# A change to a kernel

A Trainium2 kernel in Tile for eight cores. Each change is traced through the code before it is run; then its result is given, and at the end why.

## The inputs

From the reference program:

~~~python
kernel_name = 'mk_rec_standalone_d1_rec_eca47e'
def setup_float32(seed: int = 0):
    np.random.seed(seed)
    _w = jnp.asarray
    def _rec_inputs():
        import jax
        import jax.numpy as jnp
        _rk = jax.random.key(0)
        r_x = -0.000520686 + 1.00062 * jax.random.normal(jax.random.fold_in(_rk, 1), (4096, 32, 16), jnp.float32)
        return r_x
    r_x = _rec_inputs()
    def _L0_rec_setup():
        import jax, jax.numpy as jnp
        import numpy as np
        EPS = 1e-05
        ROWS, FIELDS, EMB = (4096, 32, 16)
        def _batchnorm(h, gamma, beta):
            mean = jnp.mean(h, axis=(0, 2), keepdims=True)
            var = jnp.var(h, axis=(0, 2), keepdims=True)
            return (h - mean) * jax.lax.rsqrt(var + EPS) * gamma[None, :, None] + beta[None, :, None]
        def _cin_layer(out, x, W, b, gamma, beta):
            r, _, e = x.shape
            h = jnp.einsum('rne,rfe->rnfe', out, x).reshape(r, -1, e)
            h = jnp.einsum('rce,oc->roe', h, W) + b[None, :, None]
            return _batchnorm(h, gamma, beta)
        key = jax.random.key(0)
        k = jax.random.split(key, 5)
        x = jax.random.normal(k[0], (ROWS, FIELDS, EMB), dtype=jnp.float32)
        W1 = jax.random.normal(k[1], (128, 1024), dtype=jnp.float32) * (1.0 / np.sqrt(1024))
        b1 = jax.random.normal(k[2], (128,), dtype=jnp.float32) * 0.01
        W2 = jax.random.normal(k[3], (128, 2048), dtype=jnp.float32) * (1.0 / np.sqrt(2048))
        b2 = jax.random.normal(k[4], (128,), dtype=jnp.float32) * 0.01
        g1 = jnp.ones((128,), jnp.float32)
        beta1 = jnp.zeros((128,), jnp.float32)
        g2 = jnp.ones((128,), jnp.float32)
        beta2 = jnp.zeros((128,), jnp.float32)
        return {'x': x, 'W1': W1, 'b1': b1, 'g1': g1, 'beta1': beta1, 'W2': W2, 'b2': b2, 'g2': g2, 'beta2': beta2}
    _L0_rec_all = _L0_rec_setup()
    _L0_rec_in = {k: v for k, v in _L0_rec_all.items() if k in ('W1', 'b1', 'g1', 'beta1', 'W2', 'b2', 'g2', 'beta2', )}
    del _L0_rec_all
    return {
        "r_x": r_x,
        "L0_rec_W1": _L0_rec_in["W1"],
        "L0_rec_b1": _L0_rec_in["b1"],
        "L0_rec_g1": _L0_rec_in["g1"],
        "L0_rec_beta1": _L0_rec_in["beta1"],
        "L0_rec_W2": _L0_rec_in["W2"],
        "L0_rec_b2": _L0_rec_in["b2"],
        "L0_rec_g2": _L0_rec_in["g2"],
        "L0_rec_beta2": _L0_rec_in["beta2"],
    }
def setup_inputs():
    return {k: jnp.asarray(v).astype(jnp.bfloat16) for k, v in setup_float32(0).items()}
~~~

## The kernel

This version passes the check below.

~~~python
from concourse import mybir
import concourse.bass as bass
MARKS = (0, 1, 2, 3, 8, 12, 16)
GROUPS = [(0, 1, 3), (0, 4, 3), (1, 4, 3), (2, 4, 3), (4, 5, 1), (3, 4, 3)]
POOL_GROUP = 5
ALL = [list(range(8))]
EPS = 1e-5
NTOK = 65536.0
def input_shard_spec():
    return {"r_x": (("core_a", "core_b", "hbm"), None, None)}
def kernel(tc, ins, outs):
    nc = tc.nc
    bf, f32 = mybir.dt.bfloat16, mybir.dt.float32
    A = mybir.ActivationFunctionType
    O = mybir.AluOpType
    X = mybir.AxisListType.X
    E = mybir.EngineType
    x, out = ins["r_x"], outs[0]
    diffs = set([0])
    for i, j, n in GROUPS:
        for k in range(n):
            d = (MARKS[j + k] - MARKS[i]) % 32
            diffs.add(min(d, 32 - d))
    assert diffs == set(range(17))
    with (
        tc.sbuf_pool(name="cst", bufs=1) as cp,
        tc.sbuf_pool(name="wrk", bufs=1) as wp,
        tc.tile_pool(name="dr", bufs=1, space=bass.MemoryType.DRAM) as dp,
        tc.psum_pool(name="ps", bufs=1) as pp,
        tc.manual_schedule(engines={E.PE, E.DVE, E.Activation, E.Pool, E.SP}),
    ):
        early = tc.sbuf_pool(name="early", bufs=1)
        ep = early.__enter__()
        cnt = [0]
        def psum(shape, dtype, bank):
            cnt[0] += 1
            return pp.tile(shape, dtype, name=f"ps{cnt[0]}", offset=2048 * bank)
        wz = cp.tile([128, 256], bf, name="wz")
        nc.vector.memset(wz[:], 0.0)
        def keep_warm(n, bank):
            pz = psum([128, 256], f32, bank)
            for _ in range(n):
                nc.tensor.matmul(pz[:], lhsT=wz[:, 0:128], rhs=wz[:], start=True, stop=True)
        xs = ep.tile([128, 4, 32, 16], bf, name="xs")
        xv = x.rearrange("(p a) f e -> p a (f e)", a=4)
        w1 = ep.tile([128, 1024], bf, name="w1")
        w2 = ep.tile([128, 2048], bf, name="w2")
        nc.sync.dma_start(out=xs[:, 0].rearrange("p f e -> p (f e)"), in_=xv[:, 0])
        nc.scalar.dma_start(out=w1[:], in_=ins["L0_rec_W1"][:, :])
        nc.scalar.dma_start(out=w2[:], in_=ins["L0_rec_W2"][:, :])
        nc.sync.dma_start(out=xs[:, 1:4].rearrange("p a f e -> p a (f e)"), in_=xv[:, 1:4])
        warm = cp.tile([128, 1], f32, name="warm")
        nc.vector.memset(warm[:], 1.0)
        nc.scalar.activation(out=warm[:], in_=warm[:], func=A.Sqrt)
        ident = cp.tile([128, 128], bf, name="ident")
        nc.gpsimd.memset(ident[:], 1.0)
        nc.gpsimd.affine_select(out=ident[:], in_=ident[:], compare_op=O.is_equal, fill=0.0, base=0,
                                pattern=[[-1, 128]], channel_multiplier=1)
        perm = ep.tile([128, 6, 4, 32], bf, name="perm")
        idq = ident[:].rearrange("p (q f) -> p q f", q=4)
        for n_, m in enumerate(MARKS[1:]):
            nc.vector.tensor_copy(out=perm[:, n_, :, 0 : 32 - m], in_=idq[:, :, m:32])
            nc.vector.tensor_copy(out=perm[:, n_, :, 32 - m : 32], in_=idq[:, :, 0:m])
        gb_raw = cp.tile([128, 4], bf, name="gb_raw")
        for k, nm in enumerate(("g1", "beta1", "g2", "beta2")):
            nc.sync.dma_start(out=gb_raw[:, k : k + 1], in_=ins["L0_rec_" + nm][:].unsqueeze(1))
        e16 = cp.tile([64, 128], f32, name="e16")
        nc.gpsimd.memset(e16[:], 0.0)
        for i in range(4):
            nc.gpsimd.affine_select(out=e16[:], in_=e16[:], compare_op=O.not_equal, fill=1.0, base=-16 * i,
                                    pattern=[[-1, 16], [0, 8]], channel_multiplier=1)
        mask4 = cp.tile([64, 4], f32, name="mask4")
        nc.gpsimd.memset(mask4[:], 1.0)
        nc.gpsimd.affine_select(out=mask4[:], in_=mask4[:], compare_op=O.is_ge, fill=0.0, base=0,
                                pattern=[[-16, 4]], channel_multiplier=1)
        nc.gpsimd.affine_select(out=mask4[:], in_=mask4[:], compare_op=O.is_ge, fill=0.0, base=15,
                                pattern=[[16, 4]], channel_multiplier=-1)
        m1 = cp.tile([8, 128], bf, name="m1")
        nc.gpsimd.memset(m1[:], 1.0)
        nc.gpsimd.affine_select(out=m1[:], in_=m1[:], compare_op=O.is_equal, fill=0.0, base=0,
                                pattern=[[0, 16], [1, 8]], channel_multiplier=-1)
        m2 = cp.tile([8, 4, 4, 4, 8], bf, name="m2")
        m2f = m2[:].rearrange("b j q g h -> b (j q g h)")
        nc.gpsimd.memset(m2[:], 0.0)
        for j in range(4):
            nc.gpsimd.memset(m2[:, j, :, j, :], -1.0 / NTOK)
        nc.gpsimd.affine_select(out=m2f, in_=m2f, compare_op=O.is_equal, fill=0.0, base=0,
                                pattern=[[0, 64], [1, 8]], channel_multiplier=-1)
        we = ep.tile([128, 48, 48], bf, name="we")
        w1v = w1[:].rearrange("o (u v) -> o u v", u=32)
        def wdiag(u0, v0):
            return bass.AP(we.tensor, 48 * u0 + v0, [list(we.ap[0]), [49, 32]])
        wslot, pairs = {}, [None] * 17
        n0 = 1
        for g, (i, j, n) in enumerate(GROUPS):
            for k in range(n):
                half = (MARKS[j + k] - MARKS[i]) % 32 == 16
                wslot[g, k] = 16 if half else n0
                pairs[wslot[g, k]] = (MARKS[i], MARKS[j + k])
                n0 += not half
        pairs[0] = (0, 0)
        rt = [ep.tile([128, 6, 512], bf, name=f"rt{a}") for a in range(4)]
        xt = cp.tile([128, 4, 512], bf, name="xt")
        w1t = cp.tile([128, 17, 128], bf, name="w1t")
        def xpose(dst, a):
            for k in range(4):
                for q in range(4):
                    nc.tensor.transpose(dst[32 * q : 32 * q + 32, 128 * k : 128 * k + 128], xs[:, a, :, 4 * k + q], ident[:])
        def rotmm(a, n, bank):
            t = psum([128, 512], f32, bank)
            nc.tensor.matmul(t[:], lhsT=perm[:, n].rearrange("p q f -> p (q f)"), rhs=xt[:, a], start=True, stop=True)
            return rt[a][:, n], t[:]
        psq0 = ep.tile([128, 1, 512], bf, name="psq0")
        keep_warm(10, 5)
        px = [psum([128, 1024], bf, b) for b in (7, 6)]
        xpose(px[0][:, 0:512], 0)
        nc.vector.tensor_copy(out=xt[:, 0], in_=px[0][:, 0:512])
        rots = [rotmm(0, n, n) for n in range(3)]
        xpose(px[1][:, 0:512], 1)
        rots.append(rotmm(0, 3, 3))
        nc.scalar.copy(out=rots[0][0], in_=rots[0][1])
        nc.scalar.copy(out=rots[1][0], in_=rots[1][1])
        rots.append(rotmm(0, 4, 0))
        nc.scalar.copy(out=rots[2][0], in_=rots[2][1])
        rots.append(rotmm(0, 5, 1))
        nc.vector.tensor_copy(out=we[:, 0:32, 0:32], in_=w1v)
        nc.vector.tensor_copy(out=we[:, 0:32, 32:48], in_=we[:, 0:32, 0:16])
        nc.vector.tensor_copy(out=we[:, 32:48], in_=we[:, 0:16])
        nc.vector.tensor_copy(out=xt[:, 1], in_=px[1][:, 0:512])
        xpose(px[1][:, 512:1024], 2)
        nc.vector.tensor_copy(out=xt[:, 2], in_=px[1][:, 512:1024])
        nc.scalar.copy(out=rots[3][0], in_=rots[3][1])
        xpose(px[0][:, 512:1024], 3)
        nc.scalar.copy(out=rots[4][0], in_=rots[4][1])
        xd1 = [None] + [dp.tile([4, 64, 512], bf, name=f"xd1_{a}") for a in range(1, 4)]
        xd2 = [dp.tile([32, 4, 512], bf, name=f"xd2_{a}") for a in range(4)]
        def spread(a):
            for h in range(2):
                nc.sync.dma_start(out=xd1[a][:, 32 * h : 32 * h + 32], in_=xt[:, a])
        def rotate(a):
            nc.sync.dma_start(out=rt[a][:, 0:3], in_=bass.AP(xd1[a].tensor, 512, [[64 * 512, 4], [512, 32], [1, 1536]]))
            for m in (4, 5, 6):
                nc.sync.dma_start(out=rt[a][:, m - 1], in_=xd1[a][:, MARKS[m] : MARKS[m] + 32])
        def xsrc(a, j):
            s = xd2[a][8 * j : 8 * j + 8]
            return s.rearrange("f q t -> f (q t)").unsqueeze(0).to_broadcast([16, 8, 2048])
        for b in range(4):
            pw = psum([128, 4, 128], f32, (4, 5, 6, 4)[b])
            for d in range(4 * b, 4 * b + 4):
                u, v = pairs[d]
                for n_, w_ in enumerate([(u, v), (v, u)] if d else [(0, 0)]):
                    for q in range(4):
                        nc.tensor.matmul(pw[32 * q : 32 * q + 32, d % 4], lhsT=wdiag(*w_), rhs=ident[:],
                                         start=n_ == 0, stop=n_ == (d > 0))
            nc.scalar.copy(out=w1t[:, 4 * b : 4 * b + 4], in_=pw[:])
            if b == 0:
                pw = psum([128, 128], bf, 2)
                for q in range(4):
                    nc.tensor.transpose(pw[32 * q : 32 * q + 32], wdiag(*pairs[16]), ident[:])
                nc.scalar.copy(out=w1t[:, 16], in_=pw[:])
                nc.scalar.activation(out=psq0[:, 0], in_=xt[:, 0], func=A.Square)
            if b == 3:
                nc.scalar.copy(out=xt[:, 3], in_=px[0][:, 512:1024])
        spread(1)
        spread(2)
        rotate(1)
        spread(3)
        rotate(2)
        rotate(3)
        stp = [[cp.tile([128, 10], f32, name=f"stp{l}{k}") for k in range(2)] for l in range(2)]
        for l in range(2):
            nc.gpsimd.memset(stp[l][0][:], 0.0)
            nc.gpsimd.memset(stp[l][1][:], 0.0)
            nc.gpsimd.memset(stp[l][1][:, 7:8], EPS / 8.0)
        gb = cp.tile([128, 4], f32, name="gb")
        nc.gpsimd.tensor_copy(out=gb[:], in_=gb_raw[:])
        bn = cp.tile([128, 2], f32, name="bn")
        for l in range(2):
            nc.gpsimd.tensor_scalar(out=bn[:, l : l + 1], in0=gb[:, 2 * l + 1 : 2 * l + 2], scalar1=NTOK, scalar2=None, op0=O.mult)
        b16 = cp.tile([128, 2], f32, name="b16")
        for l in range(2):
            nc.gpsimd.tensor_scalar(out=b16[:, l : l + 1], in0=gb[:, 2 * l + 1 : 2 * l + 2], scalar1=16.0, scalar2=None, op0=O.mult)
        bm = cp.tile([64, 4], f32, name="bm")
        nc.gpsimd.tensor_scalar(out=bm[:], in0=mask4[:], scalar1=bn[0:64, 0:1], scalar2=None, op0=O.mult)
        zs = {}
        def newz(l, a):
            zs[l, a] = wp.tile([128, 2048], bf, name="z", tag="z", bufs=5)
            return zs[l, a]
        def esum(z, dst, lo):
            t = wp.tile([128, 1024], bf, name="tree", tag="tree", bufs=1)
            nc.vector.tensor_tensor(out=t[lo:], in0=z[lo:, 0:1024], in1=z[lo:, 1024:2048], op=O.add)
            nc.vector.tensor_tensor(out=t[lo:, 0:512], in0=t[lo:, 0:512], in1=t[lo:, 512:1024], op=O.add)
            nc.vector.tensor_tensor(out=t[lo:, 0:256], in0=t[lo:, 0:256], in1=t[lo:, 256:512], op=O.add)
            nc.vector.tensor_tensor(out=dst, in0=t[lo:, 0:128], in1=t[lo:, 128:256], op=O.add)
        def src(a, m, n):
            return rt[a][:, m - 1 : m - 1 + n] if m else xt[:, a : a + 1]
        def sq(a):
            p = ep.tile([128, 1, 512], bf, name="psq", tag="psq", bufs=2)
            nc.scalar.activation(out=p[:, 0], in_=src(a, 0, 1)[:, 0], func=A.Square)
            return p
        def prod(a, g):
            i, j, n = GROUPS[g]
            eng = nc.gpsimd if g == POOL_GROUP else nc.vector
            p = ep.tile([128, 3, 512], bf, name="p1", tag="p1", bufs=7)
            in0 = src(a, i, 1)
            eng.tensor_tensor(out=p[:, 0:n], in0=in0.to_broadcast([128, n, 512]) if n > 1 else in0,
                              in1=src(a, j, n), op=O.mult)
            return p
        def l1mm(acc, p, d, k, first, last):
            for q in range(4):
                s = slice(32 * q, 32 * q + 32)
                nc.tensor.matmul(acc[q], lhsT=w1t[s, d, :], rhs=p[s, k, :],
                                 start=first, stop=last)
        hx, xx = {}, {}
        def load_x(a, j):
            xx[a, j] = wp.tile([128, 2048], bf, name="xx", tag="xx", bufs=8)
            nc.sync.dma_start(out=xx[a, j][:], in_=xsrc(a, j))
        def load_h(a, i):
            hx[a, i] = wp.tile([128, 2048], bf, name="hx", tag="hx", bufs=8)
            nc.sync.dma_start(out=hx[a, i][:],
                              in_=zs[0, a][16 * i : 16 * i + 16, :].unsqueeze(1).to_broadcast([16, 8, 2048]))
        def load_xh(a, part=slice(0, 8)):
            for f, n in (((load_x, 0), (load_h, 0), (load_x, 1), (load_x, 2), (load_x, 3),
                          (load_h, 1), (load_h, 2), (load_h, 3))[part]):
                f(a, n)
        sqs = {0: psq0}
        for a in range(4):
            bank = 4 * (a % 2)
            if a < 3:
                acc = psum([128, 2048], f32, bank)
                accq = [acc[:, 512 * q : 512 * q + 512] for q in range(4)]
            else:
                acc3 = [psum([128, 512], f32, bank + q) for q in range(4)]
                accq = [t[:] for t in acc3]
            ps = {0: prod(a, 0)}
            if a == 0:
                nc.vector.tensor_copy(out=rots[5][0], in_=rots[5][1])
            ps[POOL_GROUP] = prod(a, POOL_GROUP)
            for g in range(1, 5):
                ps[g] = prod(a, g)
            l1mm(accq, sqs[a], 0, 0, True, False)
            for g in range(6):
                for k in range(GROUPS[g][2]):
                    l1mm(accq, ps[g], wslot[g, k], k, False, g == 5 and k == 2)
            if a < 3:
                sqs[a + 1] = sq(a + 1)
                z = newz(0, a)
                nc.scalar.activation(out=z[:], in_=acc[:], func=A.Identity, accum_out=stp[0][0][:, a : a + 1])
                nc.scalar.activation(out=acc[:], in_=acc[:], func=A.Square, scale=1.0 / 256.0,
                                     accum_out=stp[0][1][:, a : a + 1])
        for a in range(4):
            nc.sync.dma_start(out=xd2[a][:].rearrange("f q t -> q f t"), in_=xt[:, a])
        load_xh(0, slice(0, 6))
        w2p = cp.tile([128, 4, 4, 128], bf, name="w2p")
        for i in range(4):
            nc.gpsimd.tensor_copy(out=w2p[:, i].rearrange("o j (n f) -> o j n f", n=16),
                                  in_=w2[:, 512 * i : 512 * i + 512].rearrange("o (n j f) -> o j n f", n=16, j=4))
        early.__exit__(None, None, None)
        late = tc.tile_pool(name="late", bufs=1, reuse_waits="tile")
        lp = late.__enter__()
        P2 = {}
        def prod2(a, c):
            P2[a, c] = lp.tile([128, 2048], bf, name="p2", tag="p2", bufs=16)
            eng = nc.gpsimd if c % 4 == 3 and (a, c) not in ((0, 3), (3, 11), (3, 15)) else nc.vector
            eng.tensor_tensor(out=P2[a, c][:], in0=hx[a, c // 4][:], in1=xx[a, c % 4][:], op=O.mult)
        prod2(0, 0)
        prod2(0, 1)
        def bank_sum(l, t, z, lo, col):
            n = t.shape[1]
            nc.vector.tensor_scalar(out=z[:, lo : lo + n], in0=t[:], scalar1=1.0, scalar2=0.0,
                                    op0=O.mult, op1=O.add, accum_out=stp[l][0][:, col : col + 1])
        def bank_sq(l, t, col):
            n = t.shape[1]
            junk = cp.tile([128, 512], bf, name="junk", tag="junk", bufs=2)
            nc.scalar.activation(out=junk[:, 0:n], in_=t[:], func=A.Square, scale=1.0 / 256.0,
                                 accum_out=stp[l][1][:, col : col + 1])
        z = newz(0, 3)
        pw2 = psum([128, 4, 4, 128], bf, 0)
        for i in range(4):
            for j in range(4):
                nc.tensor.transpose(pw2[:, i, j], w2p[:, i, j], ident[:])
        psel = psum([128, 512], f32, 2)
        nc.tensor.matmul(psel[:], lhsT=m1[:], rhs=m2f, start=True, stop=True)
        sel = cp.tile([128, 4, 128], bf, name="sel")
        for q in range(4):
            bank_sum(0, acc3[q], z, 512 * q, 3 + q)
            bank_sq(0, acc3[(q + 2) % 4], 3 + (q + 2) % 4)
        w2t = cp.tile([128, 4, 4, 128], bf, name="w2t")
        nc.scalar.copy(out=w2t[:].rearrange("p i j o -> p (i j o)"), in_=pw2[:].rearrange("p i j o -> p (i j o)"))
        pd = psum([128, 512], f32, 3)
        for a in range(4):
            for b in range(16):
                nc.tensor.matmul(pd[64:128, 128 * a : 128 * a + 128], lhsT=ident[:, 64:128],
                                 rhs=zs[0, a][:, 128 * b : 128 * b + 128], start=b == 0, stop=b == 15)
        def gather(dst, src_, l):
            with tc.collective(replica_groups=ALL, shared_outs=[dst[:]], sems=1) as cc:
                (recv,) = cc.sems
                n = cc.remote_dma_broadcast_einops(dst[:], src_[:], remote_sem=recv, repeat="R p f -> S p R f")
                cc.wait_inc(recv, n, acquire=[dst[:]])
        def stats_out(l):
            st = cp.tile([128, 2], f32, name=f"st{l}")
            for k in range(2):
                nc.vector.tensor_reduce(out=st[:, k : k + 1], in_=stp[l][k][:], op=O.add, axis=X)
            sta = cp.tile([128, 8, 2], f32, name=f"sta{l}")
            gather(sta, st, l)
            return sta
        def stats_in(l, sta):
            tot = cp.tile([128, 2], f32, name=f"tot{l}")
            nc.vector.tensor_reduce(out=tot[:], in_=sta[:].rearrange("p r k -> p k r"), op=O.add, axis=X)
            v = cp.tile([128, 2], f32, name=f"v{l}")
            nc.vector.scalar_tensor_tensor(out=v[:, 0:1], in0=tot[:, 0:1], scalar=1.0 / NTOK / NTOK, in1=tot[:, 0:1],
                                           op0=O.mult, op1=O.mult)
            nc.vector.tensor_scalar(out=v[:, 0:1], in0=tot[:, 1:2], scalar1=v[:, 0:1], scalar2=EPS,
                                    op0=O.subtract, op1=O.max)
            nc.scalar.activation(out=v[:, 0:1], in_=v[:, 0:1], func=A.Sqrt)
            nc.vector.reciprocal(out=v[:, 1:2], in_=v[:, 0:1])
            return tot, v[:, 1:2]
        def affine(l, tot, rstd, lo):
            ab = cp.tile([128, 3], f32, name=f"ab{l}")
            p = slice(lo, 128)
            nc.vector.tensor_scalar(out=ab[p, 2:3], in0=tot[p, 0:1], scalar1=-16.0 / NTOK, scalar2=None, op0=O.mult)
            nc.vector.tensor_scalar(out=ab[p, 0:1], in0=rstd[p], scalar1=gb[p, 2 * l : 2 * l + 1], scalar2=None, op0=O.mult)
            nc.vector.scalar_tensor_tensor(out=ab[p, 1:2], in0=ab[p, 2:3], scalar=ab[p, 0:1], in1=b16[p, l : l + 1],
                                           op0=O.mult, op1=O.add)
            return ab
        sta = stats_out(0)
        prod2(0, 2)
        tot, rstd = stats_in(0, sta)
        gate = dp.tile([128, 16], f32, name="gate")
        nc.sync.dma_start(out=gate[:], in_=sta[:].rearrange("p r k -> p (r k)"))
        load_xh(0, slice(6, 8))
        load_xh(1)
        sn4 = cp.tile([64, 2, 4], f32, name="sn4")
        nc.vector.tensor_scalar(out=sn4[:, 0], in0=mask4[:], scalar1=rstd[0:64], scalar2=gb[0:64, 0:1], op0=O.mult, op1=O.mult)
        pe_ = psum([128, 8], f32, 1)
        nc.tensor.matmul(pe_[:, 0:4], lhsT=e16[:], rhs=sn4[:, 0], start=True, stop=True)
        nc.vector.scalar_tensor_tensor(out=sn4[:, 1], in0=sn4[:, 0], scalar=tot[0:64, 0:1], in1=bm[:], op0=O.mult, op1=O.subtract)
        pe2 = psum([128, 8], f32, 0)
        nc.tensor.matmul(pe2[:, 0:4], lhsT=e16[:], rhs=sn4[:, 1], start=True, stop=True)
        sc = cp.tile([128, 2, 4], f32, name="sc")
        w2s = cp.tile([128, 4, 4, 128], bf, name="w2s")
        w2n = cp.tile([128, 4, 4, 128], bf, name="w2n")
        for i in range(4):
            nc.vector.tensor_scalar(out=w2s[:, i], in0=w2t[:, i], scalar1=pe_[:, i : i + 1], scalar2=None, op0=O.mult)
        nc.scalar.copy(out=sc[:, 1], in_=pe2[:, 0:4])
        for i in range(4):
            nc.scalar.activation(out=w2n[:, i], in_=w2t[:, i], func=A.Copy, scale=sc[:, 1, i : i + 1])
        nc.scalar.copy(out=sel[:].rearrange("p j f -> p (j f)"), in_=psel[:])
        load_xh(2)
        load_xh(3)
        for c in range(3, 8):
            prod2(0, c)
        t1 = affine(0, tot, rstd, 64)
        for c in range(8, 16):
            prod2(0, c)
        vt = cp.tile([128, 128], bf, name="vt")
        d2a = cp.tile([128, 384], bf, name="d2a")
        d2b = cp.tile([128, 128], bf, name="d2b")
        def linear(accq, a, start, stop):
            for q in range(4):
                s = slice(32 * q, 32 * q + 32)
                nc.tensor.matmul(accq[q], lhsT=vt[s, :], rhs=xt[s, a, :], start=start, stop=stop)
        def chunk(accq, a, c, q, start, stop):
            nc.tensor.matmul(accq[q], lhsT=w2s[:, c // 4, c % 4, :],
                             rhs=P2[a, c][:, 512 * q : 512 * q + 512], start=start, stop=stop)
        def evac2(acc, a):
            z = newz(1, a)
            nc.scalar.activation(out=z[:], in_=acc[:], func=A.Identity, accum_out=stp[1][0][:, a : a + 1])
            nc.scalar.activation(out=acc[:], in_=acc[:], func=A.Square, scale=1.0 / 256.0,
                                 accum_out=stp[1][1][:, a : a + 1])
        y1 = cp.tile([128, 512], bf, name="y1")
        nc.scalar.activation(out=y1[64:128], in_=pd[64:128], func=A.Identity, scale=t1[64:128, 0:1], bias=t1[64:128, 1:2])
        snd1 = cp.tile([128, 256], bf, name="snd1")
        acc = psum([128, 2048], f32, 4)
        accq = [acc[:, 512 * q : 512 * q + 512] for q in range(4)]
        for c in range(16):
            for q in range(4):
                chunk(accq, 0, c, q, c == 0, False)
            if c == 9:
                pv = psum([128, 128], f32, 1)
                for k in range(16):
                    nc.tensor.matmul(pv[:], lhsT=sel[:, k % 4, :], rhs=w2n[:, k // 4, k % 4, :], start=k == 0, stop=k == 15)
                nc.scalar.copy(out=vt[:], in_=pv[:])
                py = psum([128, 256], bf, 0)
                for b in range(4):
                    nc.tensor.transpose(py[:, 64 * b : 64 * b + 64], y1[64:128, 128 * b : 128 * b + 128], ident[64:128, 64:128])
                nc.scalar.copy(out=snd1[:], in_=py[:])
        linear(accq, 0, False, True)
        evac2(acc, 0)
        for c in range(16):
            prod2(1, c)
        rcv1 = lp.tile([128, 8, 256], bf, name="rcv1")
        rA = lp.tile([128, 8, 384], bf, name="rA")
        rB = lp.tile([128, 8, 128], bf, name="rB")
        ot = lp.tile([128, 8, 4, 192], bf, name="ot")
        ov = out.rearrange("(r p a) c -> p r (a c)", r=8, p=128)
        for a in range(1, 4):
            if a < 3:
                acc = psum([128, 2048], f32, 4 * ((a + 1) % 2))
                accq = [acc[:, 512 * q : 512 * q + 512] for q in range(4)]
            else:
                units = [(0, 512), (512, 512), (1024, 512), (1536, 256), (1792, 128), (1920, 128)]
                acc3 = [psum([128, n], f32, b) for b, (lo, n) in enumerate(units)]
                accq = [t[:] for t in acc3]
            if a < 3:
                linear(accq, a, True, False)
            else:
                def unit_linear(us):
                    for u in us:
                        lo, n = units[u]
                        p = slice(lo // 512 * 32, lo // 512 * 32 + 32)
                        nc.tensor.matmul(accq[u], lhsT=vt[p, :], rhs=xt[p, 3, lo % 512 : lo % 512 + n], start=True, stop=False)
                unit_linear(range(4))
            if a < 3:
                for c in range(16):
                    for q in range(4):
                        chunk(accq, a, c, q, False, c == 15)
                evac2(acc, a)
                for c in range(16):
                    if c == 6:
                        esum(zs[1, a - 1], d2a[:, 128 * (a - 1) : 128 * a], 0)
                    prod2(a + 1, c)
                if a == 1:
                    gather(rcv1, snd1, 0)
                    nc.gpsimd.tensor_copy(out=ot[:, :, :, 0:64], in_=rcv1[:].rearrange("p r (a c) -> p r a c", a=4))
            else:
                esum(zs[1, 2], d2a[:, 256:384], 0)
                gather(rA, d2a, 1)
                z = newz(1, 3)
                t = wp.tile([128, 1024], bf, name="tree", tag="tree", bufs=1)
                for u, (lo, n) in enumerate(units):
                    if u == 2:
                        unit_linear((4, 5))
                    if u != 1:
                        for c in range(16):
                            for v in (0, 1) if u == 0 else (u,):
                                lo, n = units[v]
                                nc.tensor.matmul(accq[v], lhsT=w2s[:, c // 4, c % 4, :], rhs=P2[3, c][:, lo : lo + n],
                                                 start=False, stop=c == 15)
                    lo, n = units[u]
                    bank_sum(1, acc3[u], z, lo, 3 + u)
                    bank_sq(1, acc3[u], (3, 4, 5, 6, 8, 9)[u])
                    if u == 5:
                        sta = stats_out(1)
                    w = n
                    d = z[:, lo : lo + n]
                    while w > 128:
                        w //= 2
                        e = t[:, 512 - w : 512]
                        nc.vector.tensor_tensor(out=e, in0=d[:, 0:w], in1=d[:, w : 2 * w], op=O.add)
                        d = e
                    if u == 0:
                        nc.vector.tensor_copy(out=t[:, 0:128], in_=d)
                    else:
                        nc.vector.tensor_tensor(out=d2b[:] if u == 5 else t[:, 0:128], in0=t[:, 0:128], in1=d, op=O.add)
        gather(rB, d2b, 2)
        tot, rstd = stats_in(1, sta)
        s2 = affine(1, tot, rstd, 0)
        bank = 0
        for r in range(8):
            for lo, hi in ((0, 2), (2, 4)) if r == 0 else ((0, 4),):
                ha = min(hi, 3)
                nc.vector.tensor_scalar(out=rA[:, r, 128 * lo : 128 * ha], in0=rA[:, r, 128 * lo : 128 * ha],
                                        scalar1=s2[:, 0:1], scalar2=s2[:, 1:2], op0=O.mult, op1=O.add)
                if hi == 4:
                    nc.vector.tensor_scalar(out=rB[:, r], in0=rB[:, r], scalar1=s2[:, 0:1], scalar2=s2[:, 1:2], op0=O.mult, op1=O.add)
                pt = psum([128, 4, 128], bf, 4 + bank % 4)
                bank += 1
                for a in range(lo, hi):
                    nc.tensor.transpose(pt[:, a], rA[:, r, 128 * a : 128 * a + 128] if a < 3 else rB[:, r], ident[:])
                nc.scalar.copy(out=ot[:, r, lo:hi, 64:192], in_=pt[:, lo:hi])
                nc.sync.dma_start(out=ov[:, r, 192 * lo : 192 * hi], in_=ot[:, r, lo:hi].rearrange("p a c -> p (a c)"))
        late.__exit__(None, None, None)
~~~

## The check

Each version is built for the chip and then run in the instruction-level simulator with its race detector on. The run must end, and the outputs must be finite and agree with the reference within bounds. A version can fail by a data race, a semaphore race, a deadlock, NaN or inf, wrong values, a read of memory that it has not written, or a refusal by the build. The simulator fills memory that was never written with NaN and refuses most reads of bytes that still belong to an earlier tile. Tile gives a tile its slot at its first write; tiles of one tag take their slots in the order in which the code first writes them, while other ready work may be reordered; a deadlock over slots is found when the kernel is built.

## Change 1, to the kernel above

~~~diff
--- before.py
+++ after.py
@@ -35,10 +35,10 @@
         def psum(shape, dtype, bank):
             cnt[0] += 1
             return pp.tile(shape, dtype, name=f"ps{cnt[0]}", offset=2048 * bank)
-        wz = cp.tile([128, 256], bf, name="wz")
+        wz = ep.tile([128, 512], bf, name="wz")
         nc.vector.memset(wz[:], 0.0)
         def keep_warm(n, bank):
-            pz = psum([128, 256], f32, bank)
+            pz = psum([128, 512], f32, bank)
             for _ in range(n):
                 nc.tensor.matmul(pz[:], lhsT=wz[:, 0:128], rhs=wz[:], start=True, stop=True)
         xs = ep.tile([128, 4, 32, 16], bf, name="xs")
@@ -111,7 +111,7 @@
             nc.tensor.matmul(t[:], lhsT=perm[:, n].rearrange("p q f -> p (q f)"), rhs=xt[:, a], start=True, stop=True)
             return rt[a][:, n], t[:]
         psq0 = ep.tile([128, 1, 512], bf, name="psq0")
-        keep_warm(10, 5)
+        keep_warm(5, 5)
         px = [psum([128, 1024], bf, b) for b in (7, 6)]
         xpose(px[0][:, 0:512], 0)
         nc.vector.tensor_copy(out=xt[:, 0], in_=px[0][:, 0:512])
@@ -130,7 +130,6 @@
         xpose(px[1][:, 512:1024], 2)
         nc.vector.tensor_copy(out=xt[:, 2], in_=px[1][:, 512:1024])
         nc.scalar.copy(out=rots[3][0], in_=rots[3][1])
-        xpose(px[0][:, 512:1024], 3)
         nc.scalar.copy(out=rots[4][0], in_=rots[4][1])
         xd1 = [None] + [dp.tile([4, 64, 512], bf, name=f"xd1_{a}") for a in range(1, 4)]
         xd2 = [dp.tile([32, 4, 512], bf, name=f"xd2_{a}") for a in range(4)]
@@ -159,8 +158,36 @@
                     nc.tensor.transpose(pw[32 * q : 32 * q + 32], wdiag(*pairs[16]), ident[:])
                 nc.scalar.copy(out=w1t[:, 16], in_=pw[:])
                 nc.scalar.activation(out=psq0[:, 0], in_=xt[:, 0], func=A.Square)
-            if b == 3:
-                nc.scalar.copy(out=xt[:, 3], in_=px[0][:, 512:1024])
+        def write2(a):
+            nc.sync.dma_start(out=xd2[a][:].rearrange("f q t -> q f t"), in_=xt[:, a])
+        def rest_of_x():
+            xpose(px[0][:, 512:1024], 3)
+            nc.scalar.copy(out=xt[:, 3], in_=px[0][:, 512:1024])
+            spread(3)
+            rotate(2)
+            rotate(3)
+        spread(1)
+        spread(2)
+        rotate(1)
+        write2(0)
+        def xsrc(a, j):
+            s = xd2[a][8 * j : 8 * j + 8]
+            return s.rearrange("f q t -> f (q t)").unsqueeze(0).to_broadcast([16, 8, 2048])
+        for b in range(4):
+            pw = psum([128, 4, 128], f32, (4, 5, 6, 4)[b])
+            for d in range(4 * b, 4 * b + 4):
+                u, v = pairs[d]
+                for n_, w_ in enumerate([(u, v), (v, u)] if d else [(0, 0)]):
+                    for q in range(4):
+                        nc.tensor.matmul(pw[32 * q : 32 * q + 32, d % 4], lhsT=wdiag(*w_), rhs=ident[:],
+                                         start=n_ == 0, stop=n_ == (d > 0))
+            nc.scalar.copy(out=w1t[:, 4 * b : 4 * b + 4], in_=pw[:])
+            if b == 0:
+                pw = psum([128, 128], bf, 2)
+                for q in range(4):
+                    nc.tensor.transpose(pw[32 * q : 32 * q + 32], wdiag(*pairs[16]), ident[:])
+                nc.scalar.copy(out=w1t[:, 16], in_=pw[:])
+                nc.scalar.activation(out=psq0[:, 0], in_=xt[:, 0], func=A.Square)
         spread(1)
         spread(2)
         rotate(1)
@@ -242,14 +269,14 @@
             for g in range(6):
                 for k in range(GROUPS[g][2]):
                     l1mm(accq, ps[g], wslot[g, k], k, False, g == 5 and k == 2)
+                if (a, g) == (0, 0):
+                    rest_of_x()
             if a < 3:
                 sqs[a + 1] = sq(a + 1)
                 z = newz(0, a)
                 nc.scalar.activation(out=z[:], in_=acc[:], func=A.Identity, accum_out=stp[0][0][:, a : a + 1])
                 nc.scalar.activation(out=acc[:], in_=acc[:], func=A.Square, scale=1.0 / 256.0,
                                      accum_out=stp[0][1][:, a : a + 1])
-        for a in range(4):
-            nc.sync.dma_start(out=xd2[a][:].rearrange("f q t -> q f t"), in_=xt[:, a])
         load_xh(0, slice(0, 6))
         w2p = cp.tile([128, 4, 4, 128], bf, name="w2p")
         for i in range(4):
@@ -329,6 +356,8 @@
         gate = dp.tile([128, 16], f32, name="gate")
         nc.sync.dma_start(out=gate[:], in_=sta[:].rearrange("p r k -> p (r k)"))
         load_xh(0, slice(6, 8))
+        for a in range(1, 4):
+            write2(a)
         load_xh(1)
         sn4 = cp.tile([64, 2, 4], f32, name="sn4")
         nc.vector.tensor_scalar(out=sn4[:, 0], in0=mask4[:], scalar1=rstd[0:64], scalar2=gb[0:64, 0:1], op0=O.mult, op1=O.mult)
~~~

### Trace

1. The diff, hunk by hunk.
 - Hunk 1: `wz` moves from `cp` to `ep` and grows to [128, 512] bf16. `pz` grows to [128, 512] f32.
 - Hunk 2: `keep_warm(10, 5)` becomes `keep_warm(5, 5)`, bank 5.
 - Hunk 3: `xpose(px[0][:, 512:1024], 3)` is removed from the preamble (bank 7).
 - Hunk 4: the `b == 3` copy into `xt[:, 3]` is removed. `write2` and `rest_of_x` are defined. `spread(1)`, `spread(2)`, `rotate(1)`, `write2(0)` are added, then a second `xsrc` and a second whole `for b in range(4)` weight loop (banks 4, 5, 6, 4 and 2; `w1t`, `psq0`). The six lines from `spread(1)` to `rotate(3)` that follow are untouched.
 - Hunk 5: `rest_of_x()` is called at `(a, g) == (0, 0)`. The final loop that wrote `xd2` is removed.
 - Hunk 6: `write2(a)` for a = 1..3 is added before `load_xh(1)`.

2. Hunk 1. `ep = early.__enter__()` stands above the `wz` line, so the name exists. The whole tile is written by `nc.vector.memset(wz[:], 0.0)` before any matmul reads it. `pz` takes 512 × 4 = 2048 bytes, exactly one bank, and the moving operand has 512 columns, the limit the Trainium skill gives for one matmul. Could `wz` be used after `early` closes? `keep_warm` has only one call, before `px`, so no. In space, `cp` loses 512 bytes and `ep` gains 1024. `ep` is about 66 KiB (`rt` 24576, `p1` 21504, `we` 4608, `xs` 4096, `w2` 4096 and smaller tiles), against about 88 KiB in `late`, which replaces it, so the peak is not set there.

3. Hunk 2. Five start/stop matmuls into bank 5, whose result nobody reads. The next tile at bank 5 is `pw` for b = 1, and its first write on PE follows in program order. Closed.

4. Hunk 3, who writes `xt`. After the change the preamble writes `xt[:, 0]` (from `px[0][:, 0:512]`), `xt[:, 1]` (from `px[1][:, 0:512]`) and `xt[:, 2]` (from `px[1][:, 512:1024]`). The one writer of `xt[:, 3]` in the passing code was `nc.scalar.copy(out=xt[:, 3], in_=px[0][:, 512:1024])` inside `if b == 3:`. That is removed. The sole writer now is the same line inside `rest_of_x`, and a definition alone emits nothing.

5. Hunk 4, first added block: `spread(1)` and `spread(2)` read `xt[:, 1]` and `xt[:, 2]`, both written. `rotate(1)` reads `xd1[1]`, both 32-row halves of which the two passes of `spread` filled. `write2(0)` reads `xt[:, 0]`, written. All four are legal DRAM/SBUF DMAs of forms already in the kernel. Closed.

6. Second weight loop. Are `pairs[0..16]`, `we` and `ident` still intact? None is written between the loops, so `w1t` receives the same values twice. b = 0 uses banks 4 and 2, b = 1 bank 5, b = 2 bank 6, b = 3 bank 4. Could this overwrite live PSUM? `rots[5]`, the last rotation still unread, is at bank 1. `px[0]` is at bank 7. `px[1]` at bank 6 had its last read, the copy into `xt[:, 2]`, before the first loop's b = 2 already took the bank. Neither live bank is among 2, 4, 5, 6. The repeated `psq0` write is again the square of `xt[:, 0]`. This is redundant work with unchanged values.

7. The untouched lines after it. They run at kernel level, in order: `spread(1)`, `spread(2)`, `rotate(1)`, `spread(3)`, `rotate(2)`, `rotate(3)`. For `spread(1)` and `spread(2)` the data is the same as before; the second write of `xd1[1]` follows a read of it by the first `rotate(1)`, an order Tile tracks on the tile. What does `spread(3)` read? With a = 3 and h = 0 it issues `nc.sync.dma_start(out=xd1[3][:, 0:32], in_=xt[:, 3])`; with h = 1 the same source goes to rows 32 to 63. The source is bytes 3072 to 4095 of each partition of `xt`.

8. Has anything written those bytes by then? The call `rest_of_x()` stands in the `for a in range(4)` loop, after `l1mm` of g = 0 for a = 0. That is dozens of lines later in program order. Can a dependency hold this DMA back until the later copy? A read depends on writes traced before it; the later `nc.scalar.copy` into `xt[:, 3]` becomes a write-after-read that waits for this DMA instead. So the DMA necessarily reads first. `xt` sits in `cp`, opened first and kept to the end, so no other tile supplies those bytes; they have never been written.

9. What follows. The unwritten bytes, filled with NaN, go to `xd1[3]`, and `rotate(3)` copies them into `rt[3][:, 0:6]`. Does this reach the output? `rest_of_x()` later transposes block 3, copies it to `xt[:, 3]`, and repeats `spread(3)`, `rotate(2)` and `rotate(3)`. `rt[3]` is first read by `prod(3, ...)` in a = 3, after that repeat. So the outputs would be overwritten with right data; the defect is the read itself, which the check names as a failure.

10. `rest_of_x` at its new place. Its transposes write bank 7 while `acc` for a = 0 holds banks 0 to 3, so the accumulation bits of that group are in other banks. `acc` for a = 1 takes banks 4 to 7, and its first matmul at bank 7 must wait for the ScalarE copy out of `px[0]`. That copy depends only on PE transposes issued earlier, so no cycle appears. `sq(3)` at the end of a = 2 reads `xt[:, 3]` after the copy. `rotate(2)` a second time precedes `prod(2, ...)`. Closed.

11. Hunks 5 and 6, `xd2`. `load_xh(0, slice(0, 6))` takes `load_x(0, 0..3)` and two `load_h`, so it needs only `xd2[0]`, filled by `write2(0)`. `load_xh(0, slice(6, 8))` is `load_h` only. `load_xh(1)` follows `write2(1)`, and `load_xh(2)` and `load_xh(3)` come later still. No read here precedes its write.

12. Weighing. The rearrangement looks as though the new block was meant to replace the old one, but the old `spread(3)` remained ahead of `rest_of_x()`. Its read of `xt[:, 3]` before any write occurs on every schedule and is the first fault met. A report of the NaN in flight rather than of the read is the nearest alternative. A pass would require an unwritten read by a DMA to go unnoticed, since the final values are repaired. The forecast is a failure by reading memory that was never written.

Verdict before the run: it reads memory that it has not written, or goes out of bounds (chance of passing: 7 in 100).

### Result

The version read memory that it had not written, or went out of bounds.

~~~text
concourse.bass_interp.WorkerFailure: Worker process crashed during simulation: 1 (exit code 1), 2 (exit code 1), 3 (exit code 1), 4 (exit code 1), 5 (exit code 1), 6 (exit code 1), 7 (exit code 1), 8 (exit code 1)
Worker 1 raised RuntimeError: Attempt to read data for sbuf tensor xt_176 (id: 23) accessed memory that's uninitialized
(The other workers' errors are in this exception's `raised`, and on stderr.)
~~~

## Trying a fix

Steps 7 and 8 found it: `xt_176` in the message is `xt`, and the uninitialized bytes are `xt[:, 3]`, read by the kernel-level `spread(3)`. `rest_of_x()` already holds `spread(3)`, `rotate(2)` and `rotate(3)` after the copy, so the three earlier calls are left over and go.

~~~diff
--- before.py
+++ after.py
@@ -192,7 +192,4 @@
         spread(2)
         rotate(1)
-        spread(3)
-        rotate(2)
-        rotate(3)
         stp = [[cp.tile([128, 10], f32, name=f"stp{l}{k}") for k in range(2)] for l in range(2)]
         for l in range(2):
~~~

The first read of `xt[:, 3]` is now `spread(3)` inside `rest_of_x()`, after its copy. `rt[2]` and `rt[3]` are filled there, before a = 2 and a = 3 read them. No tile grows. The repeated weight loop and `rotate(1)` rewrite equal values in a tracked order. The remaining risk is a later fault that the crash hid, in the late `write2` calls or around bank 7; neither shows one. Chance of passing: 90 in 100.

The patched version passed the check.

The run confirms that nothing reads `xt[:, 3]` before its copy any more; the patched version was not run on a chip. The patch cures the fault by removing the early read, and keeps everything the change moved. It leaves repeated work in place: the second weight loop, the second `xsrc`, and the second `spread(1)`, `spread(2)` and `rotate(1)`, which could be deleted as well.

## Why change 1 failed

The rule that decides the case comes from the check: a DMA may not read SBUF memory that was never written, even where later code repairs the result. Tile orders a read after the writes traced before it, so a copy written later cannot supply it. Before the change, the same kernel-level `spread(3)` stood after the `b == 3` copy.

On a chip (not run), the code rewrites `xd1[3]` and all of `rt[3]` before `prod(3, ...)` reads it, so the stray bytes reach no output: only the checker objects.

The trace in hindsight. Step 8 decided it, building on steps 4 and 7. Step 9 follows the code's data flow but goes beyond the run where it says the unwritten bytes "go to `xd1[3]`, and `rotate(3)` copies them": the simulator raised at the `xt` read, so no NaN was shown moving on. Step 2 is slightly off in "`ep` is about 66 KiB": the tiles total 66560 bytes, 65 KiB with the new `wz`; its 88 KiB for `late` is right at 90112 bytes. The patched version keeps the second weight loop, the repeated `spread(1)`, `spread(2)` and `rotate(1)`, and the moved `xd2` writes, so within the simulator it shows that steps 6, 7, 10 and 11 missed no fault in them. Step 10 leaves out one wait in "That copy depends only on PE transposes issued earlier": in the version that failed, the copy into `xt[:, 3]` also waits for the kernel-level `spread(3)` DMAs, as step 8 says. Those DMAs do not wait for the copy, so there is still no cycle. No step rested on left-out lines.

To carry over. When a producer is moved later into a helper, search for every remaining call that reads the bytes it writes, and check that each one comes after the helper's call site or was deleted.
